# A change to a kernel

A Trainium2 kernel in Tile. Each change is traced through the code before it is run; then its result is given, and at the end why.

## The inputs

The reference program's inputs, by name, type and shape:

~~~text
L0_attn_x: float32 [2, 512, 512]
L0_attn_Wq: float32 [4096, 512]
L0_attn_Wk: float32 [1024, 512]
L0_attn_Wv: float32 [1024, 512]
L0_attn_Wo: float32 [512, 4096]
L0_attn_q_norm_w: float32 [128]
L0_attn_k_norm_w: float32 [128]
L0_ffn_gate_w: int32 [1376, 512]
L0_ffn_gate_s: float32 [1376]
L0_ffn_up_w: int32 [1376, 512]
L0_ffn_up_s: float32 [1376]
L0_ffn_down_w: int32 [512, 1376]
L0_ffn_down_s: float32 [512]
~~~

## The kernel

This version passes the check below. Lines that stand in the diff are not repeated here, as marked.

~~~python
import math
from contextlib import ExitStack
import concourse.bass as bass
import concourse.tile as tile
from concourse import mybir
from concourse.bass import ts
from concourse.masks import make_identity
from concourse._compat import with_exitstack
F32 = mybir.dt.float32
I32 = mybir.dt.int32
AF = mybir.ActivationFunctionType
ALU = mybir.AluOpType
AX = mybir.AxisListType
ENG = mybir.EngineType
P = 128
B, S, DM = 2, 512, 512
H, HKV, HD = 32, 8, 128
G = H // HKV
DFF = 1376
T = B * S
NT = T // P
# ... lines 22 to 52 stand in the diff
    ctx: ExitStack,
    tc: tile.TileContext,
    x: bass.AP,
    xt: bass.AP,
    wqt: bass.AP,
    wkt: bass.AP,
    wvt: bass.AP,
    wot: bass.AP,
    qnw: bass.AP,
    knw: bass.AP,
    gwt: bass.AP,
    gs: bass.AP,
    uwt: bass.AP,
    us: bass.AP,
    dwt: bass.AP,
    ds: bass.AP,
    out: bass.AP,
):
    nc = tc.nc
    PSUM = bass.MemoryType.PSUM
    ctx.enter_context(
        tc.manual_schedule(engines={ENG.PE, ENG.DVE, ENG.Activation, ENG.Pool, ENG.SP})
# ... lines 75 to 96 stand in the diff
    def layernorm(dst, src, name):
        stats = small.tile([P, 6], F32, tag="stats", name=f"stats_{name}")
        nc.vector.bn_stats(stats, src)
        mv = small.tile([P, 2], F32, tag="mv", name=f"mv_{name}")
        nc.vector.bn_aggr(mv, stats)
        ve = small.tile([P, 1], F32, tag="ve", name=f"ve_{name}")
        nc.vector.tensor_scalar_add(ve, mv[:, 1:2], LN_EPS)
# ... lines 104 to 125 stand in the diff
                rhs=x1T[b][:, kc, :],
                start=(kc == 0),
                stop=(kc == NK - 1),
            )
            if kc < NK - 1:
                return
            if name == "g":
                pg = got["pg"]
                gcol = gs_sb[:fw, fc : fc + 1]
                sg = act.tile([P, S], F32, tag="sg", name=f"sg_{fc}_{b}")
                got["sg"] = sg
                nc.scalar.activation(sg[:fw, :], pg[:fw, :], AF.Sigmoid, scale=gcol)
                nc.vector.scalar_tensor_tensor(
                    sg[:fw, :], pg[:fw, :], gcol, sg[:fw, :], ALU.mult, ALU.mult
# ... lines 140 to 147 stand in the diff
                    ALU.mult,
                    ALU.mult,
# ... lines 150 to 172 stand in the diff
    queue = []
# ... lines 174 to 219 stand in the diff
            w_o[g] = wo
            nc.sync.dma_start(wo, wot[ts(g, G * HD), :].rearrange("(h p) c -> p h c", p=P))
# ... lines 222 to 237 stand in the diff
        nc.sync.dma_start(ds_sb, ds.to_broadcast([P, DM]))
        make_identity(nc, ident)
        nc.gpsimd.memset(nhalf, -0.5)
        for h in range(G):
            nc.gpsimd.iota(
                rel[ts(h, Q), :],
                pattern=[[1, S]],
                base=-(S - Q),
                channel_multiplier=-1,
                allow_small_or_imprecise_dtypes=True,
            )
            nc.gpsimd.affine_select(
                out=rel[ts(h, Q), :],
                in_=rel[ts(h, Q), :],
                compare_op=ALU.is_ge,
                fill=NEG_INF,
                base=S - Q,
                pattern=[[-1, S]],
                channel_multiplier=1,
            )
        pr_of = []
        for i in range(NTB):
# ... lines 260 to 266 stand in the diff
                nc.gpsimd.tensor_scalar(
# ... lines 268 to 350 stand in the diff
            got = {}
            def tile_of(a):
                w = i * P + (a + 1) * Q
                if a == 0:
                    got["nmax"] = small.tile([P, NQ], F32, tag="nmax", name=f"nmax_{key}")
                    got["den"] = small.tile([P, NQ], F32, tag="den", name=f"den_{key}")
                sc = ps_s.tile([P, S], F32, tag="sc", name=f"sc_{key}_{a}")
                nc.tensor.matmul(
                    sc[:, :w],
                    lhsT=qTs[u][:, a, :, :],
                    rhs=tiles[g, b][0][:, :w],
                    start=True,
                    stop=True,
                )
                row = pr_of[i][:, a, :w]
                nc.vector.tensor_tensor_reduce(
                    out=row,
                    in0=sc[:, :w],
                    in1=bias[g][:, S - w :],
                    scale=-1.0,
                    scalar=MAX_INIT,
                    op0=ALU.add,
                    op1=ALU.min,
                    accum_out=got["nmax"][:, a : a + 1],
                )
                nc.scalar.activation(
                    row,
                    row,
                    AF.Exp,
                    bias=got["nmax"][:, a : a + 1],
                    scale=-1.0,
                    accum_out=got["den"][:, a : a + 1],
                )
                if a == NQ - 1:
                    qTs.pop(u)
            def divide():
                rden = small.tile([P, NQ], F32, tag="rden", name=f"rden_{key}")
                nc.vector.reciprocal(rden, got["den"])
                for c in range(NQ):
# ... lines 390 to 401 stand in the diff
                for a in range(NQ):
                    nc.tensor.transpose(pt[:, ts(a, P)], pr_of[i][:, a, ts(j, P)], ident)
                if j % 2 == 0:
# ... lines 405 to 416 stand in the diff
                    rhs=prTs.pop((u, j)),
                    start=(j == 0),
# ... lines 419 to 525 stand in the diff
            down += 1
            fw = min(P, DFF - fc * P)
# ... lines 528 to 542 stand in the diff
            )
        z = ffn.tile([P, DM], F32, tag="z", name=f"z_{t}", bufs=2)
        nc.vector.tensor_tensor(z, po, ds_sb, ALU.mult)
        nc.gpsimd.tensor_add(z, z, y[:, t, :])
        o = ffn.tile([P, DM], F32, tag="o", name=f"o_{t}", bufs=2)
        layernorm(o, z, f"b{t}")
        nc.sync.dma_start(out[ts(t, P), :], o)
def kernel(**inputs):
    import numpy as np
    import concourse.bacc as bacc
    from concourse.bass_utils import run_bass_kernel_spmd
    a = {k: np.asarray(v) for k, v in inputs.items()}
    x = a["L0_attn_x"].reshape(T, DM)
    def columns(v):
        padded = np.zeros(NF * P, v.dtype)
        padded[:DFF] = v
        return padded.reshape(NF, P).T
    laid_out = {
        "x": x,
        "xt": x.T,
        "wqt": a["L0_attn_Wq"].T,
        "wkt": a["L0_attn_Wk"].T,
        "wvt": a["L0_attn_Wv"].T,
        "wot": a["L0_attn_Wo"].T,
        "qnw": a["L0_attn_q_norm_w"].reshape(HD, 1),
        "knw": a["L0_attn_k_norm_w"].reshape(HD, 1),
        "gwt": a["L0_ffn_gate_w"].T,
        "gs": columns(a["L0_ffn_gate_s"]),
        "uwt": a["L0_ffn_up_w"].T,
        "us": columns(a["L0_ffn_up_s"]),
        "dwt": a["L0_ffn_down_w"].T,
        "ds": a["L0_ffn_down_s"].reshape(1, DM),
    }
    nc = bacc.Bacc("TRN2", target_bir_lowering=False, num_devices=1)
    arrays, args = {}, []
    for name, v in laid_out.items():
        v = np.ascontiguousarray(v)
        arrays[f"in_{name}_dram"] = v
        args.append(
            nc.dram_tensor(
                f"in_{name}_dram", v.shape, mybir.dt.from_np(v.dtype), kind="ExternalInput"
            ).ap()
        )
    args.append(nc.dram_tensor("out_dram", (T, DM), F32, kind="ExternalOutput").ap())
    with tile.TileContext(nc) as tc:
        post_ln_block(tc, *args)
    r = run_bass_kernel_spmd(nc, [arrays], core_ids=[0])
    return r.results[0]["out_dram"].reshape(B, S, DM)
~~~

## The check

Each version is built for the chip and then run in the instruction-level simulator with its race detector on. The run must end, and the outputs must be finite and agree with the reference within bounds. A version can fail by a data race, a semaphore race, a deadlock, NaN or inf, wrong values, a read of memory that it has not written, or a refusal by the build. The simulator fills memory that was never written with NaN and refuses most reads of bytes that still belong to an earlier tile. Tile gives a tile its slot at its first write; tiles of one tag take their slots in the order in which the code first writes them, while other ready work may be reordered; a deadlock over slots is found when the kernel is built.

## Change 1, to the kernel above

~~~diff
--- before.py
+++ after.py
@@ -22,31 +22,47 @@
 NTB = S // P
 NK = DM // P
 NF = -(-DFF // P)
+NH = NF // 2 + 1
 Q = 32
 NQ = P // Q
+W3 = 3 * HD
+WO = DM // 2
 RMS_EPS = 1e-6
 LN_EPS = 1e-5
 NEG_INF = -1e30
 MAX_INIT = 3e38
-LEAD = 3
+LEAD = 2
 _START = 2 ** (-(2 ** (-(math.log2(H) - 3))))
 SLOPES = [_START * _START**i for i in range(H)]
 MM = 512 * 4 / 2.4e3
 TR = 0.107
-def merge(main, fill):
-    total_m = sum(c for c, _ in main) or 1.0
-    total_f = sum(c for c, _ in fill) or 1.0
-    i = j = 0
-    dm = df = 0.0
-    while i < len(main) or j < len(fill):
-        if j >= len(fill) or (i < len(main) and dm / total_m < df / total_f):
-            c, f = main[i]
-            i += 1
-            dm += c
+def cols(n):
+    return n / 512 * MM
+def merge(*streams):
+    streams = [s for s in streams if s]
+    total = [sum(p[0] for p in s) or 1e-3 for s in streams]
+    done = [0.0] * len(streams)
+    at = [0] * len(streams)
+    last = [0.0] * len(streams)
+    now = 0.0
+    while True:
+        open_ = [k for k, s in enumerate(streams) if at[k] < len(s)]
+        if not open_:
+            return
+        ready = {k: last[k] + streams[k][at[k]][1] for k in open_}
+        due = [k for k in open_ if ready[k] <= now + 1e-6]
+        if due:
+            k = min(due, key=lambda k: (streams[k][at[k]][0] > 0, done[k] / total[k]))
         else:
-            c, f = fill[j]
-            j += 1
-            df += c
+            k = min(open_, key=lambda k: ready[k])
+        cost, _, f = streams[k][at[k]]
+        f()
+        at[k] += 1
+        done[k] += cost
+        now += cost
+        last[k] = now
+def run(pieces):
+    for _, _, f in pieces:
         f()
 @with_exitstack
 def post_ln_block(
@@ -75,22 +91,21 @@
     )
     const = ctx.enter_context(tc.tile_pool(name="const", bufs=1))
     small = ctx.enter_context(tc.tile_pool(name="small", bufs=4))
-    wst = ctx.enter_context(tc.tile_pool(name="wst", bufs=2))
+    xts = ctx.enter_context(tc.tile_pool(name="xts", bufs=B))
+    big = ctx.enter_context(tc.tile_pool(name="big", bufs=3))
     act = ctx.enter_context(tc.tile_pool(name="act", bufs=2))
-    ps_mm = ctx.enter_context(tc.tile_pool(name="ps_mm", bufs=2, space=PSUM))
+    ps_f = ctx.enter_context(tc.tile_pool(name="ps_f", bufs=3, space=PSUM))
     ps_s = ctx.enter_context(tc.tile_pool(name="ps_s", bufs=2, space=PSUM))
     ps_t = ctx.enter_context(tc.tile_pool(name="ps_t", bufs=2, space=PSUM))
-    ps_o = ctx.enter_context(tc.tile_pool(name="ps_o", bufs=2, space=PSUM))
+    ps_o = ctx.enter_context(tc.tile_pool(name="ps_o", bufs=1, space=PSUM))
     y = const.tile([P, NT, DM], F32, tag="y", name="y")
-    xts = ctx.enter_context(tc.tile_pool(name="xts", bufs=B))
     xT = [xts.tile([P, NK, S], F32, tag="xT", name=f"xT_{b}") for b in range(B)]
     x1T = {}
-    hT = {0: const.tile([P, NF, S], F32, tag="hT", name="hT_0")}
     gs_sb = const.tile([P, NF], F32, tag="gs", name="gs_sb")
     us_sb = const.tile([P, NF], F32, tag="us", name="us_sb")
     ds_sb = const.tile([P, DM], F32, tag="ds", name="ds_sb")
     ident = const.tile([P, P], F32, tag="ident", name="ident")
-    nhalf = const.tile([P, G + 1], F32, tag="nhalf", name="nhalf")
+    nhalf = const.tile([P, 2 * (G + 1)], F32, tag="nhalf", name="nhalf")
     rel = const.tile([P, S], F32, tag="rel", name="rel")
     def rsqrt(dst, src, n):
         nc.gpsimd.tensor_tensor(dst, src, nhalf[:, :n], ALU.pow)
@@ -104,22 +119,74 @@
         rstd = small.tile([P, 1], F32, tag="rstd", name=f"rstd_{name}")
         rsqrt(rstd, ve, 1)
         nc.vector.tensor_scalar(dst, src, mv[:, 0:1], rstd, ALU.subtract, ALU.mult)
-    def ffn_up(fc, b):
+    def sums_a(s, a, eng):
+        eng[0].tensor_tensor(s[0], a[1][0], a[1][1], ALU.add)
+        eng[1].tensor_tensor(s[2], a[0][0], a[1][0], ALU.subtract)
+        eng[0].tensor_tensor(s[1], s[0], a[0][0], ALU.subtract)
+        eng[0].tensor_tensor(s[3], a[0][1], s[1], ALU.subtract)
+    def sums_b(t, b, eng):
+        eng[0].tensor_tensor(t[0], b[0][1], b[0][0], ALU.subtract)
+        eng[1].tensor_tensor(t[1], b[1][1], t[0], ALU.subtract)
+        eng[0].tensor_tensor(t[2], b[1][1], b[0][1], ALU.subtract)
+        eng[1].tensor_tensor(t[3], b[1][0], t[1], ALU.subtract)
+    def seven(a, s, b, t, width, name, done, gap):
+        bank = {}
+        plan = [
+            (1, "a", lambda c: a(0, 0, c), lambda c: b(0, 0, c), 0.0),
+            (2, "c", lambda c: a(0, 1, c), lambda c: b(1, 0, c), 0.0),
+            (5, "b", lambda c: s(0, c), lambda c: t(0, c), 0.0),
+            (6, "a", lambda c: s(1, c), lambda c: t(1, c), 0.0),
+            (7, "a", lambda c: s(2, c), lambda c: t(2, c), gap),
+            (4, "a", lambda c: a(1, 1, c), lambda c: t(3, c), gap),
+            (3, "b", lambda c: s(3, c), lambda c: b(1, 1, c), 0.0),
+        ]
+        fresh = {1, 2, 5}
+        def mm(which, k, c, lhs, rhs):
+            if which in fresh and c == 0:
+                bank[k] = ps_f.tile([P, width], F32, tag="f", name=f"p{k}_{name}")
+            nc.tensor.matmul(
+                bank[k],
+                lhsT=lhs(c),
+                rhs=rhs(c),
+                start=(which in fresh and c == 0),
+                stop=(c == 1),
+                skip_group_check=True,
+            )
+            if c == 1:
+                done(which, bank[k])
+        pieces = []
+        for which, k, lhs, rhs, g in plan:
+            for c in range(2):
+                pieces.append(
+                    (
+                        cols(width),
+                        g if c == 0 else 0.0,
+                        lambda which=which, k=k, c=c, lhs=lhs, rhs=rhs: mm(which, k, c, lhs, rhs),
+                    )
+                )
+        return pieces
+    hT = {}
+    stage = {}
+    def ffn_up(n, fc, b):
         f0, fw = fc * P, min(P, DFF - fc * P)
         got = {}
         pieces = []
         def load():
-            for name, src in (("g", gwt), ("u", uwt)):
-                wi = wst.tile([P, NK, P], I32, tag=f"w{name}i", name=f"w{name}i_{fc}_{b}")
+            if not stage:
+                st = big.tile([P, 6, NK, P], F32, tag="w", name="stage")
+                stage["i"] = st.bitcast(I32)
+                stage["f"] = st
+            for k, (name, src) in enumerate((("g", gwt), ("u", uwt))):
+                wi = stage["i"][:, k]
                 nc.sync.dma_start(
                     wi[:, :, :fw], src[:, f0 : f0 + fw].rearrange("(kc p) f -> p kc f", p=P)
                 )
-                wf = wst.tile([P, NK, P], F32, tag=f"w{name}f", name=f"w{name}f_{fc}_{b}")
+                wf = stage["f"][:, 2 + 2 * k + n % 2]
                 nc.gpsimd.tensor_copy(wf[:, :, :fw], wi[:, :, :fw])
                 got[name] = wf
         def mm(name, kc):
             if kc == 0:
-                got["p" + name] = ps_mm.tile([P, S], F32, tag="mm", name=f"p{name}_{fc}_{b}")
+                got["p" + name] = ps_f.tile([P, S], F32, tag="f", name=f"p{name}_{fc}_{b}")
             nc.tensor.matmul(
                 got["p" + name][:fw, :],
                 lhsT=got[name][:, kc, :fw],
@@ -140,8 +207,11 @@
                 )
             else:
                 ucol = us_sb[:fw, fc : fc + 1]
+                half, k = divmod(fc, NH)
+                if (b, half) not in hT:
+                    hT[b, half] = hidden(b, half)
                 nc.vector.scalar_tensor_tensor(
-                    hT[b][:fw, fc, :],
+                    hT[b, half][:fw, k, :],
                     got["pu"][:fw, :],
                     ucol,
                     got["sg"][:fw, :],
@@ -150,23 +220,16 @@
                 )
         for name in ("g", "u"):
             for kc in range(NK):
-                pieces.append((MM, lambda name=name, kc=kc: mm(name, kc)))
+                pieces.append((MM, 0.0, lambda name=name, kc=kc: mm(name, kc)))
         return load, pieces
-    def norm1(t):
-        layernorm(y[:, t, :], y[:, t, :], f"a{t}")
-    def x1_transpose(t):
-        pt = ps_t.tile([P, NK, P], F32, tag="pt", name=f"ptx_{t}")
-        for kc in range(NK):
-            nc.tensor.transpose(pt[:, kc, :], y[:, t, ts(kc, P)], ident)
-        b, i = divmod(t, NTB)
-        if i == 0:
-            x1T[b] = xts.tile([P, NK, S], F32, tag="xT", name=f"x1T_{b}")
-        nc.vector.tensor_copy(x1T[b][:, :, ts(i, P)], pt)
+    def hidden(b, half):
+        pool, tag = (big, "w") if b == 0 else (ffn, f"h{half}")
+        return pool.tile([P, NH, S], F32, tag=tag, name=f"hT_{b}_{half}")
     ups = [(fc, b) for b in range(B) for fc in range(NF)]
     loaded = {}
     def load_up(n):
         if n < len(ups):
-            load, pieces = ffn_up(*ups[n])
+            load, pieces = ffn_up(n, *ups[n])
             load()
             loaded[n] = pieces
     next_up = 0
@@ -174,46 +237,63 @@
     def up_pieces(budget):
         nonlocal next_up, queue
         got, spent = [], 0.0
-        while spent < budget:
+        while spent < budget and (queue or next_up < len(ups)):
             if not queue:
-                queue = loaded.pop(next_up)
                 n = next_up
                 next_up += 1
-                c0, f0 = queue[-1]
-                def last(f0=f0, n=n):
-                    f0()
+                queue = list(range(2 * NK))
+                owner["n"] = n
+            n, k = owner["n"], queue.pop(0)
+            def piece(n=n, k=k):
+                loaded[n][k][2]()
+                if k == 2 * NK - 1:
+                    loaded.pop(n)
                     load_up(n + 2)
-                queue[-1] = (c0, last)
-            got.append(queue.pop(0))
-            spent += got[-1][0]
+            got.append((MM, 0.0, piece))
+            spent += MM
         return got
+    owner = {}
+    def x1_transpose(t):
+        b, i = divmod(t, NTB)
+        pt = ps_t.tile([P, NK, P], F32, tag="pt", name=f"ptx_{t}")
+        for kc in range(NK):
+            nc.tensor.transpose(pt[:, kc, :], y[:, t, ts(kc, P)], ident)
+        if i == 0:
+            x1T[b] = xts.tile([P, NK, S], F32, tag="xT", name=f"x1T_{b}")
+        nc.vector.tensor_copy(x1T[b][:, :, ts(i, P)], pt)
+    def norm_pieces(t):
+        return [
+            (0.0, 1.5, lambda: layernorm(y[:, t, :], y[:, t, :], f"a{t}")),
+            (4 * TR, 4.0, lambda: x1_transpose(t)),
+        ]
     with ExitStack() as att:
         xp = att.enter_context(tc.tile_pool(name="xp", bufs=1))
         wpool = att.enter_context(tc.tile_pool(name="wpool", bufs=2))
-        kvp = att.enter_context(tc.tile_pool(name="kvp", bufs=4))
-        qp = att.enter_context(tc.tile_pool(name="qp", bufs=LEAD + 2))
+        kvp = att.enter_context(tc.tile_pool(name="kvp", bufs=3))
+        qp = att.enter_context(tc.tile_pool(name="qp", bufs=2 * LEAD + 2))
         soft = att.enter_context(tc.tile_pool(name="soft", bufs=2))
-        tmp = att.enter_context(tc.tile_pool(name="tmp", bufs=2))
+        tmp = att.enter_context(tc.tile_pool(name="tmp", bufs=1))
         qw = xp.tile([P, 1], F32, tag="qw", name="qw")
         kw = xp.tile([P, 1], F32, tag="kw", name="kw")
-        w_q, w_kv, w_o, bias = {}, {}, {}, {}
-        def load_q(g, split):
-            wq = wpool.tile([P, NK, G * HD], F32, tag="wq", name=f"wq_{g}")
-            w_q[g] = wq
-            src = wqt[:, ts(g, G * HD)].rearrange("(kc p) c -> p kc c", p=P)
+        sx = [xp.tile([P, 4, 2, 2, P], F32, tag=f"sx{b}", name=f"sx_{b}") for b in range(B)]
+        t_o = xp.tile([P, 4, 2, WO], F32, tag="to", name="t_o")
+        w_qkv, w_o, bias = {}, {}, {}
+        t_q = {}
+        def load_qkv(g, split):
+            w = big.tile([P, NK, 2, W3], F32, tag="w", name=f"w_{g}")
+            w_qkv[g] = w
+            src = wqt[:, ts(g, G * HD)].rearrange("(kc p) (n c) -> p kc n c", p=P, n=2)
             if split:
                 for kc in range(NK):
-                    nc.sync.dma_start(wq[:, kc, :], src[:, kc, :])
-                    nc.sync.dma_start(xT[0][:, kc, :], xt[ts(kc, P), :S])
+                    nc.sync.dma_start(w[:, kc, :, : 2 * HD], src[:, kc])
+                    nc.scalar.dma_start(xT[0][:, kc, :], xt[ts(kc, P), :S])
             else:
-                nc.sync.dma_start(wq, src)
-        def load_kv(g):
-            wkv = wpool.tile([P, NK, 2 * HD], F32, tag="wkv", name=f"wkv_{g}")
-            w_kv[g] = wkv
-            for j, src in enumerate((wkt, wvt)):
+                for n in range(2):
+                    nc.sync.dma_start(w[:, :, n, : 2 * HD], src[:, :, n, :])
+            for n, other in enumerate((wkt, wvt)):
                 nc.sync.dma_start(
-                    wkv[:, :, ts(j, HD)],
-                    src[:, ts(g, HD)].rearrange("(kc p) c -> p kc c", p=P),
+                    w[:, :, n, 2 * HD :],
+                    other[:, ts(g, HD)].rearrange("(kc p) c -> p kc c", p=P),
                 )
         def load_o(g):
             wo = wpool.tile([P, G, DM], F32, tag="wo", name=f"wo_{g}")
@@ -222,16 +302,16 @@
         units = [(g, b, i) for g in range(HKV - 2) for b in range(B) for i in range(NTB)]
         units += [(g, b, i) for b in range(B) for g in (HKV - 2, HKV - 1) for i in range(NTB)]
         NU = len(units)
-        load_q(0, True)
-        load_kv(0)
-        nc.sync.dma_start(qw, qnw)
-        nc.sync.dma_start(kw, knw)
+        pairs = units[::2]
+        NP = len(pairs)
+        load_qkv(0, True)
+        nc.scalar.dma_start(qw, qnw)
+        nc.scalar.dma_start(kw, knw)
         for kc in range(NK):
-            nc.sync.dma_start(xT[1][:, kc, :], xt[ts(kc, P), S:])
+            nc.scalar.dma_start(xT[1][:, kc, :], xt[ts(kc, P), S:])
         load_o(0)
         nc.sync.dma_start(y, x.rearrange("(t p) c -> p t c", p=P))
-        load_q(1, False)
-        load_kv(1)
+        load_qkv(1, False)
         load_o(1)
         nc.sync.dma_start(gs_sb, gs)
         nc.sync.dma_start(us_sb, us)
@@ -260,7 +340,24 @@
             pr = xp.tile([P, NQ, (i + 1) * P], F32, tag=f"pr{i}", name=f"pr{i}")
             nc.vector.memset(pr, 0.0)
             pr_of.append(pr)
-        nc.vector.tensor_scalar_mul(qw, qw, 1.0 / math.sqrt(HD))
+        def x_blocks(b):
+            v = xT[b].rearrange("p kc (q r c) -> p kc q r c", q=2, r=2)
+            return [[v[:, 2 * k : 2 * k + 2, :, r, :] for k in range(2)] for r in range(2)]
+        def make_sx(b, eng):
+            sums_a([sx[b][:, k] for k in range(4)], x_blocks(b), eng)
+        def make_tq(g, eng=None):
+            t = big.tile([P, 4, 2, W3], F32, tag="w", name=f"tq_{g}")
+            w = w_qkv[g]
+            blocks = [[w[:, 2 * r : 2 * r + 2, n, :] for n in range(2)] for r in range(2)]
+            sums_b([t[:, k] for k in range(4)], blocks, eng or (nc.vector, nc.gpsimd))
+            t_q.clear()
+            t_q[g] = t
+        def make_to(g):
+            w = w_o[g]
+            blocks = [
+                [w[:, 2 * r : 2 * r + 2, n * WO : (n + 1) * WO] for n in range(2)] for r in range(2)
+            ]
+            sums_b([t_o[:, k] for k in range(4)], blocks, (nc.vector, nc.gpsimd))
         def make_bias(g):
             bg = soft.tile([P, S], F32, tag="bias", name=f"bias_{g}")
             for h in range(G):
@@ -268,83 +365,128 @@
                     bg[ts(h, Q), :], rel[ts(h, Q), :], SLOPES[g * G + h], 1.0, ALU.mult, ALU.mult
                 )
             bias[g] = bg
-        make_bias(0)
-        tiles, qTs, ns, prs, prTs, pos, aTs = {}, {}, {}, {}, {}, {}, {}
-        def project(u, home=(ps_mm, "mm")):
-            g, b, i = u
-            t = b * NTB + i
-            key = f"{g}_{t}"
-            ps = {}
-            def mm(name, kc):
-                w = w_q[g] if name == "pq" else w_kv[g]
-                if kc == 0:
-                    ps[name] = home[0].tile([P, w.shape[2]], F32, tag=home[1], name=f"{name}_{key}")
-                nc.tensor.matmul(
-                    ps[name],
-                    lhsT=xT[b][:, kc, ts(i, P)],
-                    rhs=w[:, kc, :],
-                    start=(kc == 0),
-                    stop=(kc == NK - 1),
-                )
-                if kc < NK - 1:
-                    return
-                if name == "pq":
-                    ps["sq"] = tmp.tile([P, G + 1, HD], F32, tag="sq", name=f"sq_{key}")
-                    nc.scalar.activation(
-                        ps["sq"][:, :G, :], ps["pq"].rearrange("p (h d) -> p h d", h=G), AF.Square
+        tiles, qTs, cs, prTs, pos, aTs = {}, {}, {}, {}, {}, {}
+        def project(p, plain):
+            g, b, i = pairs[p]
+            c = tmp.tile([P, 2, 2, W3], F32, tag="c", name=f"c_{p}")
+            cs[p] = c
+            w = w_qkv[g]
+            if plain:
+                pieces = []
+                bank = {}
+                def mm(r, n, kc):
+                    if kc == 0:
+                        bank[0] = ps_f.tile([P, W3], F32, tag="f", name=f"pp_{p}_{r}_{n}")
+                    nc.tensor.matmul(
+                        bank[0],
+                        lhsT=xT[b][:, kc, ts(i + r, P)],
+                        rhs=w[:, kc, n, :],
+                        start=(kc == 0),
+                        stop=(kc == NK - 1),
                     )
+                    if kc == NK - 1:
+                        if n == 0:
+                            nc.scalar.copy(c[:, r, n, :], bank[0])
+                        else:
+                            nc.vector.tensor_copy(c[:, r, n, :], bank[0])
+                for r in range(2):
+                    for n in range(2):
+                        for kc in range(NK):
+                            pieces.append(
+                                (cols(W3), 0.0, lambda r=r, n=n, kc=kc: mm(r, n, kc))
+                            )
+                return pieces
+            def done(which, bank):
+                if which == 1:
+                    nc.scalar.copy(c[:, 0, 0, :], bank)
+                elif which == 2:
+                    nc.vector.tensor_tensor(c[:, 0, 0, :], bank, c[:, 0, 0, :], ALU.add)
+                elif which == 5:
+                    got["b"] = bank
+                elif which == 6:
+                    nc.scalar.copy(c[:, 0, 1, :], bank)
+                elif which == 7:
+                    nc.scalar.copy(c[:, 1, 1, :], bank)
+                elif which == 4:
+                    nc.vector.tensor_tensor(c[:, 1, 1, :], got["b"], c[:, 1, 1, :], ALU.add)
+                    nc.scalar.copy(c[:, 1, 0, :], bank)
                 else:
-                    finish()
-            def finish():
-                pq = ps["pq"].rearrange("p (h d) -> p h d", h=G)
-                pkv = ps["pkv"].rearrange("p (h d) -> p h d", h=2)
-                sq = ps["sq"]
+                    nc.vector.tensor_tensor(c[:, 0, 1, :], bank, c[:, 0, 1, :], ALU.add)
+            got = {}
+            return seven(
+                lambda r, k, ch: xT[b][:, 2 * k + ch, ts(i + r, P)],
+                lambda k, ch: sx[b][:, k, ch, i // 2, :],
+                lambda r, n, ch: w[:, 2 * r + ch, n, :],
+                lambda k, ch: t_q[g][:, k, ch, :],
+                W3,
+                f"q{p}",
+                done,
+                1.2,
+            )
+        def heads(p):
+            g, b, i = pairs[p]
+            c = cs[p].rearrange("p r n w -> p r (n w)")
+            got = {}
+            def square():
                 if i == 0:
                     tiles[g, b] = (
                         kvp.tile([P, S], F32, tag="kT", name=f"kT_{g}_{b}"),
                         kvp.tile([P, NTB, HD], F32, tag="v", name=f"v_{g}_{b}"),
                     )
-                nc.scalar.activation(sq[:, G, :], pkv[:, 0, :], AF.Square)
-                nc.scalar.copy(tiles[g, b][1][:, i, :], pkv[:, 1, :])
-                ms = small.tile([P, G + 1], F32, tag="ms", name=f"ms_{key}")
-                nc.vector.tensor_reduce(ms, sq, AX.X, ALU.add)
+                sq = tmp.tile([P, 2, G + 1, HD], F32, tag="sq", name=f"sq_{p}")
+                got["sq"] = sq
+                for r in range(2):
+                    nc.scalar.activation(
+                        sq[:, r].rearrange("p h d -> p (h d)"), c[:, r, : 5 * HD], AF.Square
+                    )
+            def root():
+                ms = small.tile([P, 2, G + 1], F32, tag="ms", name=f"ms_{p}")
+                nc.vector.tensor_reduce(ms, got["sq"], AX.X, ALU.add)
                 nc.vector.tensor_scalar(ms, ms, 1.0 / HD, RMS_EPS, ALU.mult, ALU.add)
-                inv = small.tile([P, G + 1], F32, tag="inv", name=f"inv_{key}")
-                rsqrt(inv, ms, G + 1)
-                n = tmp.tile([P, G + 1, HD], F32, tag="n", name=f"n_{key}")
-                ps["inv"], ps["n"] = inv, n
-                ns[u] = ps
-            pieces = [(MM, lambda kc=kc: mm("pq", kc)) for kc in range(NK)]
-            pieces += [(MM / 2, lambda kc=kc: mm("pkv", kc)) for kc in range(NK)]
-            return pieces
-        def normalize_qk(u):
-            g, b, i = u
-            ps = ns[u]
-            pq = ps["pq"].rearrange("p (h d) -> p h d", h=G)
-            pkv = ps["pkv"].rearrange("p (h d) -> p h d", h=2)
-            n, inv = ps["n"], ps["inv"]
-            nc.vector.tensor_tensor(
-                n[:, :G, :], pq, inv[:, :G].unsqueeze(2).to_broadcast([P, G, HD]), ALU.mult
-            )
-            nc.vector.tensor_scalar_mul(n[:, G, :], pkv[:, 0, :], inv[:, G : G + 1])
-        def transpose_qk(u):
-            g, b, i = u
-            n = ns.pop(u)["n"]
-            kT = tiles[g, b][0]
-            ptq = ps_t.tile([P, G, P], F32, tag="pt", name=f"ptq_{g}_{b}_{i}")
-            for h in range(G):
-                nc.tensor.transpose(ptq[:, h, :], n[:, h, :], ident)
-            qT = qp.tile([P, NQ, G, Q], F32, tag="qT", name=f"qT_{g}_{b}_{i}")
-            qTs[u] = qT
-            nc.scalar.activation(
-                qT,
-                ptq.rearrange("p h (a r) -> p a h r", a=NQ),
-                AF.Copy,
-                scale=qw,
-            )
-            ptk = ps_t.tile([P, P], F32, tag="pt", name=f"ptk_{g}_{b}_{i}")
-            nc.tensor.transpose(ptk, n[:, G, :], ident)
-            nc.vector.tensor_scalar_mul(kT[:, ts(i, P)], ptk, kw)
+                inv = small.tile([P, 2, G + 1], F32, tag="inv", name=f"inv_{p}")
+                rsqrt(
+                    inv.rearrange("p r h -> p (r h)"),
+                    ms.rearrange("p r h -> p (r h)"),
+                    2 * (G + 1),
+                )
+                got["inv"] = inv
+            def scale(r):
+                n = got["sq"][:, r]
+                nc.gpsimd.tensor_tensor(
+                    n,
+                    c[:, r, : 5 * HD].rearrange("p (h d) -> p h d", h=G + 1),
+                    got["inv"][:, r].unsqueeze(2).to_broadcast([P, G + 1, HD]),
+                    ALU.mult,
+                )
+                nc.gpsimd.tensor_copy(tiles[g, b][1][:, i + r, :], c[:, r, 5 * HD :])
+            def transpose(r):
+                n = got["sq"][:, r]
+                key = f"{g}_{b}_{i + r}"
+                ptq = ps_t.tile([P, G, P], F32, tag="pt", name=f"ptq_{key}")
+                for h, k in enumerate((0, 1, 3, 4)):
+                    nc.tensor.transpose(ptq[:, h, :], n[:, k, :], ident)
+                qT = qp.tile([P, NQ, G, Q], F32, tag="qT", name=f"qT_{key}")
+                qTs[g, b, i + r] = qT
+                nc.scalar.activation(
+                    qT, ptq.rearrange("p h (a r) -> p a h r", a=NQ), AF.Copy, scale=qw
+                )
+            def transpose_k():
+                ptk = ps_t.tile([P, 2, P], F32, tag="pt", name=f"ptk_{p}")
+                for r in range(2):
+                    nc.tensor.transpose(ptk[:, r, :], got["sq"][:, r, 2, :], ident)
+                nc.vector.tensor_scalar_mul(
+                    tiles[g, b][0][:, i * P : (i + 2) * P], ptk.rearrange("p r c -> p (r c)"), kw
+                )
+                cs.pop(p)
+            return [
+                (0.0, 0.9, square),
+                (0.0, 1.7, root),
+                (0.0, 1.7, lambda: scale(0)),
+                (0.0, 1.0, lambda: scale(1)),
+                (4 * TR, 1.5, lambda: transpose(0)),
+                (4 * TR, 0.7, lambda: transpose(1)),
+                (2 * TR, 0.7, transpose_k),
+            ]
         def scores(u):
             g, b, i = u
             key = f"{g}_{b}_{i}"
@@ -390,12 +532,15 @@
                     wc = i * P + (c + 1) * Q
                     rc = pr_of[i][:, c, :wc]
                     nc.gpsimd.tensor_scalar(rc, rc, rden[:, c : c + 1], 1.0, ALU.mult, ALU.mult)
-            cost = [max(2 * TR, (i * P + (a + 1) * Q) / S * MM) for a in range(NQ)]
-            return [(cost[a], lambda a=a: tile_of(a)) for a in range(NQ)], (0.0, divide)
-        def transposes(u):
+            cost = [max(0.14, cols(i * P + (a + 1) * Q)) for a in range(NQ)]
+            pieces = [
+                (cost[a], 0.0 if a == 0 else 0.6, lambda a=a: tile_of(a)) for a in range(NQ)
+            ]
+            return pieces + [(0.0, 1.8, divide)]
+        def attend(u):
             g, b, i = u
             key = f"{g}_{b}_{i}"
-            def block(j):
+            def transpose(j):
                 prT = soft.tile([P, S], F32, tag="prT", name=f"prT_{key}_{j}", bufs=NTB + 1)
                 prTs[u, j] = prT
                 pt = ps_t.tile([P, S], F32, tag="pt", name=f"pt_{key}_{j}")
@@ -405,12 +550,9 @@
                     nc.scalar.copy(prT, pt)
                 else:
                     nc.vector.tensor_copy(prT, pt)
-            return [(4 * TR, lambda j=j: block(j)) for j in range(i + 1)]
-        def values(u):
-            g, b, i = u
-            def block(j):
+            def values(j):
                 if j == 0:
-                    pos[u] = ps_o.tile([P, S], F32, tag="po", name=f"pa_{g}_{b}_{i}")
+                    pos[u] = ps_o.tile([P, S], F32, tag="po", name=f"pa_{key}")
                 nc.tensor.matmul(
                     pos[u],
                     lhsT=tiles[g, b][1][:, j, :],
@@ -419,107 +561,133 @@
                     stop=(j == i),
                 )
                 if j == i:
-                    aT = soft.tile([P, G, P], F32, tag="aT", name=f"aT_{g}_{b}_{i}")
-                    aTs[u] = aT
+                    p, r = divmod(units.index(u), 2)
+                    if r == 0:
+                        aTs[p] = soft.tile([P, 2, G, P], F32, tag="aT", name=f"aT_{p}")
                     nc.scalar.copy(
-                        aT.rearrange("p h (a r) -> p a h r", a=NQ),
+                        aTs[p][:, r].rearrange("p h (a r) -> p a h r", a=NQ),
                         pos.pop(u).rearrange("p (a h r) -> p a h r", a=NQ, h=G),
                     )
-            return [(MM, lambda j=j: block(j)) for j in range(i + 1)]
-        def project_out(u):
-            g, b, i = u
+            pieces = [(4 * TR, 0.5 if j else 0.0, lambda j=j: transpose(j)) for j in range(i + 1)]
+            pieces += [(MM, 0.9 if j == 0 else 0.0, lambda j=j: values(j)) for j in range(i + 1)]
+            return pieces
+        def project_out(p):
+            g, b, i = pairs[p]
             t = b * NTB + i
             got = {}
-            def mm(h):
-                if h == 0:
-                    got["po"] = ps_o.tile([P, DM], F32, tag="po", name=f"po_{g}_{t}")
-                nc.tensor.matmul(
-                    got["po"],
-                    lhsT=aTs[u][:, h, :],
-                    rhs=w_o[g][:, h, :],
-                    start=(h == 0),
-                    stop=(h == G - 1),
-                )
-                if h == G - 1:
-                    nc.vector.tensor_tensor(y[:, t, :], y[:, t, :], got["po"], ALU.add)
-                    aTs.pop(u)
-            return [(MM, lambda h=h: mm(h)) for h in range(G)]
-        def run(pieces):
-            for _, f in pieces:
-                f()
-        def qk_pieces(u):
-            return [(0.0, lambda: normalize_qk(u)), (5 * TR, lambda: transpose_qk(u))]
-        homes = [(ps_mm, "mm"), (ps_s, "sc"), (ps_o, "po")]
-        for n in range(LEAD):
-            run(project(units[n], homes[n]))
-            if n > 0:
-                run(qk_pieces(units[n - 1]))
-        run(qk_pieces(units[LEAD - 1])[:1])
-        started = {}
+            def a_blocks():
+                a = aTs[p]
+                return [[a[:, r, 2 * k : 2 * k + 2, :] for k in range(2)] for r in range(2)]
+            def prepare():
+                got["s"] = tmp.tile([P, 4, 2, P], F32, tag="so", name=f"so_{p}")
+                sums_a([got["s"][:, k] for k in range(4)], a_blocks(), (nc.gpsimd, nc.vector))
+            def add(r, n, bank):
+                cell = y[:, t + r, n * WO : (n + 1) * WO]
+                nc.vector.tensor_tensor(cell, cell, bank, ALU.add)
+            def done(which, bank):
+                if which == 1:
+                    add(0, 0, bank)
+                elif which == 2:
+                    add(0, 0, bank)
+                elif which == 5:
+                    add(1, 1, bank)
+                elif which == 6:
+                    add(0, 1, bank)
+                elif which == 7:
+                    add(1, 1, bank)
+                elif which == 4:
+                    add(1, 0, bank)
+                else:
+                    add(0, 1, bank)
+                    aTs.pop(p)
+            pieces = seven(
+                lambda r, k, ch: aTs[p][:, r, 2 * k + ch, :],
+                lambda k, ch: got["s"][:, k, ch, :],
+                lambda r, n, ch: w_o[g][:, 2 * r + ch, n * WO : (n + 1) * WO],
+                lambda k, ch: t_o[:, k, ch, :],
+                WO,
+                f"o{p}",
+                done,
+                1.2,
+            )
+            return prepare, pieces
+        make_sx(0, (nc.gpsimd, nc.gpsimd))
+        make_tq(0, (nc.vector, nc.vector))
+        nc.vector.tensor_scalar_mul(qw, qw, 1.0 / math.sqrt(HD))
+        make_bias(0)
+        run(project(0, True))
+        merge(project(1, False), heads(0))
+        make_sx(1, (nc.gpsimd, nc.gpsimd))
+        made_q, made_o = 0, None
+        after = heads(1)
+        out_of = {}
         for s in range(NU + 2):
-            main, fill = [], []
+            p = s // 2
             cur = units[s] if s < NU else None
             prev = units[s - 1] if 0 < s <= NU else None
-            old = units[s - 2] if 1 < s else None
-            ahead = units[s + LEAD] if s + LEAD < NU else None
+            streams = []
             if cur is not None:
                 g, b, i = cur
                 if b == 0 and i == 0 and g + 1 < HKV:
                     make_bias(g + 1)
-            if ahead is not None and ahead[1] == 0 and ahead[2] == 0 and ahead[0] > 1:
-                load_q(ahead[0], False)
-                load_kv(ahead[0])
-            if old is not None and old[1] == 0 and old[2] == 0 and old[0] > 1:
-                load_o(old[0])
-            if s == 0:
-                main.append((0.0, lambda: None))
-                fill.append(qk_pieces(units[LEAD - 1])[1])
-            sc, divide = scores(cur) if cur is not None else ([], None)
-            tr = transposes(prev) if prev is not None else []
-            va = values(prev) if prev is not None else []
-            while sc or tr:
-                if sc:
-                    main.append(sc.pop(0))
-                if tr:
-                    main.append(tr.pop(0))
-            main += va[:1]
-            if divide is not None:
-                main.append(divide)
-            main += va[1:]
-            if s == NU:
-                fill += up_pieces(3.0)
-            if ahead is not None:
-                fill += project(ahead)
-            if old is not None:
-                out_p = project_out(old)
-                fill += out_p[:2]
-                if ahead is not None:
-                    fill.append(qk_pieces(ahead)[0])
-                fill += out_p[2:]
-            elif ahead is not None:
-                fill.append(qk_pieces(ahead)[0])
-            if ahead is not None:
-                fill.append(qk_pieces(ahead)[1])
-            if s >= 3:
-                done = units[s - 3]
-                if done[0] == HKV - 1:
-                    t = done[1] * NTB + done[2]
-                    norm1(t)
-                    fill += [(4 * TR, lambda t=t: x1_transpose(t))]
-            if s == NU - 6:
-                load_up(0)
-                load_up(1)
-            if ahead is None and s >= NU - 2:
-                fill += up_pieces(6.0)
-            merge(main, fill)
-        norm1(NT - 1)
+                streams.append(scores(cur))
+            if prev is not None:
+                main = attend(prev)
+                if s % 2 == 0:
+                    out_of[p - 1] = project_out(p - 1)
+                    main.append((0.0, 0.9, out_of[p - 1][0]))
+                streams.append(main)
+            if s % 2 == 0:
+                if p >= 1:
+                    go, bo, io = pairs[p - 1]
+                    if go != made_o:
+                        made_o = go
+                        streams.append([(0.0, 0.5, lambda go=go: make_to(go))])
+                if s == 0:
+                    streams.append(after)
+                if p + LEAD < NP:
+                    gq, bq, iq = pairs[p + LEAD]
+                    streams.append(project(p + LEAD, False))
+                    after = heads(p + LEAD)
+                else:
+                    after = []
+            else:
+                if after:
+                    streams.append(after)
+                if p >= 1:
+                    streams.append(out_of.pop(p - 1)[1])
+                    go, bo, io = pairs[p - 1]
+                    if (go, bo, io) == (go, 1, 2) and go + 2 < HKV:
+                        pass
+                if p + 1 + LEAD < NP:
+                    gq, bq, iq = pairs[p + 1 + LEAD]
+                    if gq != made_q:
+                        made_q = gq
+                        streams.append([(0.0, 2.0, lambda gq=gq: make_tq(gq))])
+            if s % 2 == 1:
+                if p + 1 + LEAD < NP:
+                    gq, bq, iq = pairs[p + 1 + LEAD]
+                    if bq == 0 and iq == 0 and gq + 1 < HKV and gq >= 1:
+                        streams.append([(0.0, 6.0, lambda gq=gq: load_qkv(gq + 1, False))])
+                if p >= 2:
+                    gl, bl, il = pairs[p - 2]
+                    if il == 2 and bl == 1 and gl + 2 < HKV:
+                        streams.append([(0.0, 0.0, lambda gl=gl: load_o(gl + 2))])
+            if s % 2 == 0 and p >= 2 and pairs[p - 2][0] == HKV - 1:
+                g0, b0, i0 = pairs[p - 2]
+                for r in range(2):
+                    streams.append(norm_pieces(b0 * NTB + i0 + r))
+            if p + LEAD >= NP and s >= NU - 4:
+                if not loaded:
+                    load_up(0)
+                    load_up(1)
+                streams.append(up_pieces(9.0 if s % 2 == 0 else 2.5))
+            merge(*streams)
     ffn = ctx.enter_context(tc.tile_pool(name="ffn", bufs=1))
-    hT[1] = ffn.tile([P, NF, S], F32, tag="hT1", name="hT_1")
     wd = ffn.tile([P, NF, DM], F32, tag="wd", name="wd")
-    run(up_pieces(3.0))
-    x1_transpose(NT - 1)
+    merge(up_pieces(12.0), norm_pieces(NT - 2), norm_pieces(NT - 1))
     down = 0
-    while next_up < len(ups):
+    while queue or next_up < len(ups):
         run(up_pieces(2 * NK * MM))
         if down < NF:
             fc = down
@@ -528,15 +696,15 @@
             wi = ffn.tile([P, DM], I32, tag="wdi", name=f"wdi_{fc}", bufs=2)
             nc.sync.dma_start(wi[:fw, :], dwt[fc * P : fc * P + fw, :])
             nc.gpsimd.tensor_copy(wd[:fw, fc, :], wi[:fw, :])
-    run(queue)
     for t in range(NT):
         b, i = divmod(t, NTB)
-        po = ps_o.tile([P, DM], F32, tag="po", name=f"pd_{t}")
+        po = ps_f.tile([P, DM], F32, tag="f", name=f"pd_{t}")
         for fc in range(NF):
             fw = min(P, DFF - fc * P)
+            half, k = divmod(fc, NH)
             nc.tensor.matmul(
                 po,
-                lhsT=hT[b][:fw, fc, ts(i, P)],
+                lhsT=hT[b, half][:fw, k, ts(i, P)],
                 rhs=wd[:fw, fc, :],
                 start=(fc == 0),
                 stop=(fc == NF - 1),
~~~

### Trace

1. The hunks, in order.
   - Constants and `merge`: LEAD becomes 2, and `merge` takes streams of (cost, gap, f).
   - Pools: `big` (3 slots, tag "w"), `ps_f` 3, `ps_o` 1; `nhalf` widens to 10 columns.
   - `sums_a`, `sums_b`, `seven`: a seven-product block multiply in banks a, c, b.
   - `ffn_up`, `hidden`, `up_pieces`: a six-part `stage` tile, and `hT` split into halves of NH=6.
   - Norm pieces and the x1 transposes.
   - Attention pools: `kvp` 3, `qp` 6, `tmp` 1; loads move to `load_qkv`.
   - `project` and `heads` work on pairs through a tile `c`, tag "c" in `tmp`.
   - `attend`, `project_out`, the startup, the step loop and the FFN tail.

2. Is the algebra right? `t[3] = b[1][0] - t[1]` is the negated last sum, so product 4 is added. Bank a holds P1, then P1+P6, then +P7, then the lower-left block. Bank b holds P5, then P5+P3. `project` copies bank a at 6 into c01 and at 7 into c11, adds P5 to c11 at 4, and adds P5+P3 to c01 at 3. All four blocks are correct, and `project_out` adds the same terms to y.

3. Do the accumulation flags survive? Products 1, 2 and 5 start with `c == 0`; 6, 7, 4 and 3 never start. The PSUM page of the Trainium skill says that last_mm has no effect on the bits and that a synchronised read in the middle of a group is allowed. Each tile has its own bank, so no other start clears it.

4. PSUM totals 3+2+2+1 = 8 banks. Can tag "f" run short? `seven` holds a and c, then a and b. Even steps project and odd steps project out, never both. An `ffn_up` chunk holds one of pg or pu. The maximum is three live.

5. Space during attention, in bytes. const 21184, small 1408, xts 16384, big 36864, act 4096: 79936. xp 45120, wpool 16384, kvp 12288, qp 12288, soft 22528, tmp 15360: 123968. The sum is 203904 against about 212992 (208 KiB), which leaves roughly 9 KiB. It fits.

6. Tag "w", three slots of 12288. Startup holds w_0, w_1, tq_0. At s=3, pair 4 has g=1, and project(3) was issued at s=2, so w_0 and tq_0 are finished. tq_1 (gap 2.0) and w_2 (gap 6.0) take their slots. Pairs 24..31 run g = 6,6,7,7,6,6,7,7: w_6, w_7 and one tq. At s=60 every projection is issued (pair 31 at s=58), so `stage` and the two b=0 halves fit.

7. Other lifetimes. A kT/v set allocated at s=2q-3 is last read at 2q+4, with a new set every four steps: two live of three. qT: at most five of six. aT: two of two. w_o[gl+2] is loaded one odd step after the last project_out that reads w_o[gl]. x1T[0] at s=56 follows the last b=0 projection at s=50.

8. Could the r=1 transpose run before `x1T[b]` exists? Both norm streams have equal gaps, and ties take the lower index, so r=0 goes first. x1T[0] is complete at s=58, before the first up piece at s=60. 57 up pieces are issued by the tail, so b=1 (from piece 88) comes after x1T[1]. Eleven `wd` loads fit in the remaining 119 pieces.

9. Column layout in `heads`: q0 q1 k q2 q3 v. Heads (0,1,3,4), key 2 and v at `5 * HD` match. GpSimd touches only c, sq, inv and v, all in SBUF. `nhalf` covers 10 columns.

10. Tag "c": `tmp` has `bufs=1` and `c = tmp.tile([P, 2, 2, W3], F32, tag="c", ...)`. Do two c tiles overlap? In steady state project(p+2) runs on an even step, its `heads` on the next odd step, and the next project after that, so one slot suffices.

11. Startup differs: `run(project(0, True))`, then `merge(project(1, False), heads(0))`. c_0 is full; `heads(0)` reads it in `square` (ACT) and in `scale(0)` and `scale(1)` (Pool). By hand: matmul cost `cols(384)` = 0.64. At now=0 only the project stream is due, `square` being ready at 0.9. P1 chunk 0 brings now=0.64, still below 0.9. P1 chunk 1 brings 1.28, and inside that piece `done(1)` issues `nc.scalar.copy(c[:, 0, 0, :], bank)`, the first write of c_1. Only then is `square` due, and it is issued on the same engine.

12. c_1 needs the slot of c_0, whose release depends on all accessors, `square` and both `scale` calls among them. `scale` needs inv, which needs the reduce of sq, which `square` writes. `square` stands behind the copy on ACT. The kernel opens `tc.manual_schedule(engines={ENG.PE, ENG.DVE, ENG.Activation, ENG.Pool, ENG.SP})`, and the whole of `merge` exists to fix issue order. If ACT keeps that order, the copy waits for a release that only the instruction behind it can start. The Trainium skill's PSUM page also calls the ScalarE queue strict FIFO.

13. Could `square` be moved ahead as ready work? Under a free scheduler it could: nothing in `heads(0)` reads c_1, so the data alone forms no cycle. The manual schedule names Activation, which speaks against that.

14. The overlap repeats at s=0, where `streams.append(after)` puts `heads(1)` beside project(2). There the copy of c_2 is again due near 1.28, before the Pool reads of c_1 near 4 to 5. On DVE, the P2 add to c_2 at about 2.56 would precede the root reduce at about 2.6, a second cycle of the same kind.

15. Weighing: the arithmetic, banks, space and other tags close. What remains is the single slot of tag "c" at startup, where ACT meets the write of c_1 before the read that frees c_0. With Activation in program order this is met on every build. The doubt is whether the builder lifts the ready `square` past the blocked copy. The forecast is a slot deadlock found at build, with a pass as the alternative.

Verdict before the run: it deadlocks (chance of passing: 36 in 100).

### Result

The version deadlocked.

~~~text
DeadlockException: Deadlock detected!
Tile c_1_215 (needed by I-219, InstTensorCopy from kernel.py::401) is waiting for a slot of tag 'c' of pool 'tmp' (bufs=1); all of that tag's slots are held by c_0_190.
If the tiles on a line above must be live at the same time, raise bufs= for their tag or give some of them another tag.
  line 755, in kernel: with tile.TileContext(nc) as tc:
~~~

## Trying a fix

Steps 11 and 12 found it, and step 14 its repeat: I-219 is the copy in `done(1)`, c_1_215 waits, and c_0_190 holds the only slot of tag 'c'. A second slot keeps the overlap of `project` and `heads` at startup and at s=0.

~~~diff
--- before.py
+++ after.py
@@ -369,5 +369,5 @@
         def project(p, plain):
             g, b, i = pairs[p]
-            c = tmp.tile([P, 2, 2, W3], F32, tag="c", name=f"c_{p}")
+            c = tmp.tile([P, 2, 2, W3], F32, tag="c", name=f"c_{p}", bufs=2)
             cs[p] = c
             w = w_qkv[g]
~~~

At startup c_0 and c_1 are live, at s=0 c_1 and c_2, later one at a time, so two slots suffice. The extra 6144 bytes bring the attention total to 210048 of about 212,800, leaving about 2,800. Tags "sq" and "so" keep one slot: each tile's uses are issued before the next tile's first write. The risk is the thin margin, or a fault that this deadlock hid, such as one in the `bitcast` staging; a pass looks likelier. Chance of passing: 80 in 100.

The patched version passed the check.

The pass confirms that two slots suffice and that the added bytes fit; the patched version was not run on a chip. The patch cures the fault for the check, since c_1 and c_2 each get a free slot. It adds no order and gives up 6144 bytes of SBUF per partition, but no part of the change. Issuing `heads(0)` before `project(1, False)`, and `heads(1)` before project(2), would also break the cycle, at the price of both overlaps.

## Why change 1 failed

A tile's slot is freed only after every access to it. So while no other slot of the tag is free and each engine keeps its issue order, the next tile's first write, and whatever waits for that write, must not stand on any engine ahead of those accesses or of anything they depend on. The rule follows from slots being taken at first write, with `ENG.Activation` in the manual schedule. Before the change, `homes = [(ps_mm, "mm"), (ps_s, "sc"), (ps_o, "po")]` gave each startup unit a PSUM pool of its own.

On a chip. The build stops while the instructions are being ordered, so no program exists and nothing reaches a chip.

The trace in hindsight. The forecast was right, and steps 11 and 12 decided it: 0.64 is below 0.9, so the c_1 copy is issued before `square`.

Step 14 is false in its times. "due near 1.28" omits the score tile: 0.14 + 2 × 0.64 = 1.42, and that copy too precedes `square`. "about 2.56" should be 2.70 or 2.84 (a tie in `merge` leaves it open). "about 2.6" should be no earlier than 3.12, that is 1.42 + 1.7. The Pool reads "near 4 to 5" start no earlier than 4.82 and 5.82. Its order stands, but no run showed that second cycle by itself; the patched version lacks it, having two slots.

On step 13, the result shows that the builder did not lift c_0's reads past the blocked copy. It does not single out `square`: at startup the P2 add to c_1, at 2.56, also stands ahead of the root reduce, due at 2.98, on VectorE.

Step 9 is incomplete where it says that GpSimd touches only c, sq, inv and v: `rsqrt` also reads ms and nhalf there. Both are in SBUF, so its conclusion stands.

To carry over. When a change merges one unit's readers with the next unit's writer, count the slots of the shared tag at startup as well as in the steady loop. Where they do not cover the overlap and the schedule is manual, check on each engine whether the new tile's first write, or work that waits for it, is issued before an access to the old tile or before anything such an access depends on.
